# A change to a kernel

A Trainium2 kernel in raw Bass. Each change is traced through the code before it is run; then its result is given, and at the end why.

## The inputs

From the reference program:

~~~python
kernel_name = 'mk_macaron_d2_jaxref_r8_0b451f'
~~~

The reference program's inputs, by name, type and shape:

~~~text
L0_attn_x: float32 [4, 1024, 128]
L0_attn_w_qkv: float32 [384, 128]
L0_attn_b_qkv: float32 [384]
L0_attn_w_proj: float32 [128, 128]
L0_attn_b_proj: float32 [128]
L0_ffn_router_w: float32 [8, 128]
L0_ffn_w_gate: float32 [8, 256, 128]
L0_ffn_w_up: float32 [8, 256, 128]
L0_ffn_w_down: float32 [8, 128, 256]
L1_attn_Wq: float32 [16, 128, 8]
L1_attn_Wk: float32 [16, 128, 8]
L1_attn_Wv: float32 [16, 128, 8]
L1_attn_gn_weight: float32 [128]
L1_attn_gn_bias: float32 [128]
L1_attn_Wout: float32 [128, 128]
L1_ffn_w_gate: float32 [352, 128]
L1_ffn_w_up: float32 [352, 128]
L1_ffn_w_down: float32 [128, 352]
~~~

## The kernel

This version passes the check below. Parts that the changes do not touch are left out, as marked.

~~~python
import concourse.bass as bass
from concourse import mybir
from contextlib import ExitStack
F32 = mybir.dt.float32
F32R = mybir.dt.float32r
BF16 = mybir.dt.bfloat16
I32 = mybir.dt.int32
ALU = mybir.AluOpType
ACT = mybir.ActivationFunctionType
AX = mybir.AxisListType
P = 128
BATCH, SEQ, C = 4, 1024, 128
TOKENS = BATCH * SEQ
TILES = TOKENS // P
GT = 4
GROUPS = TILES // GT
GW = GT * P
BANK = 512
# ... lines 19 to 23 left out
HEADS, HD = 16, 8
BT = SEQ // P
ATT_SCALE = HD ** -0.5
PARTS = 3
JH = 4
HG = HEADS // JH
AG = BATCH * HG
SLOTS = 3
# ... lines 32 to 34 left out
INNER, FB = 352, 16
NB_C, NB_I = C // FB, INNER // FB
CHUNKS = [(lo, min(P, INNER - lo)) for lo in range(0, INNER, P)]
GU_TILES = -(-2 * INNER // P)
class Chain:
# ... lines 40 to 43 left out
    def __call__(self, ins):
        self.mark(ins)
        self.eng.wait_ge(self.sem, self.base + self.k)
    def mark(self, ins):
        self.k += 1
        ins.then_inc(self.sem, 1)
def stage_sems(ctx, nc, name, sems):
    return {s: ctx.enter_context(nc.semaphore(f"{name}_{s}")) for s in sems.split()}
def macaron(nc, a, out):
    ctx = ExitStack()
    with ctx:
        def sb(name, shape, dt=F32):
            return ctx.enter_context(nc.sbuf_tensor(name, shape, dt))
        x = sb("x", [P, TILES, C])
        stats = sb("stats", [P, TILES, 6])
        mean = sb("mean", [P, TILES])
        rstd = sb("rstd", [P, TILES])
        ln_a, ln_b, ln_c = (sb(f"ln_{k}", [P, GT]) for k in "abc")
        ln_half, ln_minus, ln_perc, ln_eps = (sb(f"ln_{k}", [P, GT]) for k in ("half", "minus", "perc", "eps"))
        minus_half = sb("minus_half", [P, TILES])
        neg_magic = sb("neg_magic", [P, 1])
        ident = sb("ident", [P, P])
        xn = sb("xn", [P, 2, GW])
        PS = ctx.enter_context(nc.psum_tensor("PS", [P, 8 * BANK], F32))
        def bank(n, count=1):
            return PS[:, n * BANK:(n + count) * BANK]
# ... lines 70 to 76 left out
        xT_hi = sb("xT_hi", [P, 2 * GW], F32R)
        xT_lo = sb("xT_lo", [P, 2 * GW], F32R)
        plane = sb("plane", [P, TOKENS])
        xT, V = plane, plane[:, :].rearrange("p (t c) -> p t c", c=C)
# ... lines 81 to 86 left out
        largest, mult = (sb(f"r_{k}", [P, 2, TILES]) for k in ("largest", "mult"))
        shared = sb("shared", [P, 4096])
        sg = shared[:, 0:1024].rearrange("p (n w) -> p n w", n=2)
        h = shared[:, 1024:3072].rearrange("p (n w) -> p n w", n=4)
        xTf = shared[:, 3072:4096].rearrange("p (n w) -> p n w", n=2)
        OC = shared
        probs = sb("probs", [P, 2, JH, GW])
# ... lines 94 to 98 left out
        b_qk = sb("b_qk", [P, 2])
        b_v = sb("b_v", [P, C])
        b_proj = sb("b_proj", [P, C])
        ident_b = sb("ident_b", [P, P], BF16)
        QS, ROOM = SLOTS * 2 * STRIPS * SEQ, 20480
        qk_all = sb("qk_all", [P, ROOM], BF16)
        qs = qk_all[:, 0:QS].rearrange("p (s k j w) -> p s k j w", s=SLOTS, k=2, j=STRIPS)
        parts = qk_all[:, QS:QS + 4 * PARTS * GW].rearrange("p (u i k w) -> p u i k w", u=2, i=PARTS, k=2)
        Vg = sb("Vg", [P, 2, BT, JH, 32])
        SC = sb("SC", [P, 2, SEQ])
        compact_sums = sb("compact_sums", [P, HEADS * SEQ // P])
        OTs = sb("OTs", [P, SEQ])
        neg = sb("neg", [P, JH * BT])
        neg_half = [sb(f"neg_half{h}", [P, 2, STRIPS, STRIPS * BT]) for h in range(2)]
        neg_r = sb("neg_r", [P, 2, JH * BT])
        neg_p = sb("neg_p", [P, PARTS, JH * BT], BF16)
        negT = sb("negT", [PARTS * JH * BT, P], BF16)
        space = qk_all[:, :].bitcast(F32)
        taken = [0]
        def carve(n):
            taken[0] += n
            assert taken[0] <= ROOM // 2
            return space[:, taken[0] - n:taken[0]]
# ... lines 122 to 135 stand in the diff
        rxn, rxT, qd, kd = (carve(2 * P).rearrange("p (u w) -> p u w", u=2) for _ in range(4))
        pj = carve(8 * P).rearrange("p (u w) -> p u w", u=2)
        kT, vs = pj[:, :, P:2 * P], pj[:, :, 3 * P:4 * P]
        qm, vm = (carve(2 * JH * P).rearrange("p (u j w) -> p u j w", u=2, j=JH) for _ in range(2))
        rtmp, state = carve(P), carve(P)
        ro, cn = carve(2 * SEQ), carve(SEQ)
        rst = carve(12).rearrange("p (a k) -> p a k", k=3)
        moments, gm, gvar, grstd = carve(2), carve(4), carve(1), carve(1)
        pd = shared[:, 0:HG * JH * P].rearrange("p (g j l) -> p g j l", g=HG, j=JH)
        kconst = probs[:, :, :, :].rearrange("p a j w -> p (a j w)")
        at = [0]
        def const(n):
            at[0] += n
            return kconst[:, at[0] - n:at[0]]
        k_decay, k_row, k_col = const(HEADS * P), const(JH), const(JH * C).rearrange("p (j c) -> p j c", j=JH)
        k_qd, k_kd, k_blk, k_avg, k_g128 = const(P), const(C), const(C), const(C), const(1)
        wret = sb("wret", [P, 3 * C])
        wout = sb("wout", [P, C])
        gn = sb("gn", [P, 2])
        ld = stage_sems(ctx, nc, "ld", "fp4 ret wret x_first x_rest w wd small ident half att ones ident_b whi wlo stored")
        ln = stage_sems(ctx, nc, "ln", "stats link rstd")
        moe = {n: stage_sems(ctx, nc, f"moe{n}", "xn xT_ps xT hi lo logit_ps logits shifted exped gates gu silu0 silu h y x_acc")
               for n in (0, 2)}
# ... lines 159 to 165 stand in the diff
        dve_step = ctx.enter_context(nc.semaphore("dve_step"))
        sums = nc.dram_tensor("sums", (BATCH, HEADS, SEQ), F32, kind="Internal").ap()
        inverse = nc.dram_tensor("inverse", (BATCH, HEADS, SEQ), F32, kind="Internal").ap()
        split = nc.dram_tensor("split", (2, PARTS, BATCH, C, SEQ), BF16, kind="Internal").ap()
        block = ctx.enter_context(nc.Block())
        E_LAST = GROUPS * EXPERTS
        def wait(eng, sem, value):
            if not isinstance(value, int) or value > 0:
                eng.wait_ge(sem, value)
        def more(g, ahead=1):
            return not isinstance(g, int) or g + ahead < GROUPS
        def later(g, first):
            return not isinstance(g, int) or g >= first
        def rolled(eng, turn):
            turn(0, 0)
            turn(1, 1)
            with eng.Fori(2, GROUPS - 3, 2) as g0:
                turn(g0, 0)
                turn(g0 + 1, 1)
            turn(GROUPS - 2, 0)
            turn(GROUPS - 1, 1)
        def ln_stats(dve, g):
            for j in range(GT):
# ... lines 189 to 191 left out
        def ln_finish(pool, n, g):
# ... lines 193 to 200 left out
            tt(mean[:, bass.ds(g * GT, GT)], ln_a[:, :], (ln_minus if n in (3, 5) else ln_half)[:, :], ALU.mult)
# ... lines 202 to 206 left out
            last = tt(rstd[:, bass.ds(g * GT, GT)], ln_c[:, :], minus_half[:, 0:GT], ALU.pow)
            last.then_inc(ln["rstd"], 1)
            pool.wait_ge(ln["rstd"], n * GROUPS + g + 1)
        def normalise(dve, dst, n, g, done):
            t = g * GT
            dve.wait_ge(ln["rstd"], n * GROUPS + g + 1)
            for j in range(GT):
                last = dve.tensor_scalar(dst[:, j * P:(j + 1) * P], x[:, t + j, :], mean[:, bass.ds(t + j, 1)],
                                         rstd[:, bass.ds(t + j, 1)], ALU.subtract, ALU.mult)
            last.then_inc(done, 1)
# ... lines 217 to 221 left out
        def moe_tokens(dve, n, g):
            wait(dve, moe[n]["xT_ps"], g - 1)
            normalise(dve, xn[:, g % 2, :], n, g, moe[n]["xn"])
        def moe_transposes(pe, n, g, b):
            s = moe[n]
            pe.wait_ge(s["xn"], g + 1)
            wait(pe, s["xT"], g)
            for j in range(GT):
                last = pe.transpose(bank(b)[:, j * P:(j + 1) * P], xn[:, g % 2, j * P:(j + 1) * P], ident[:, :])
            last.then_inc(s["xT_ps"], 1)
        def moe_copy(act, n, g, b):
            act.wait_ge(moe[n]["xT_ps"], g + 1)
            act.activation(xT[:, g * GW:(g + 1) * GW], bank(b), ACT.Copy).then_inc(moe[n]["xT"], 1)
        def moe_logits(pe, n, g, b):
            s = moe[n]
            pe.wait_ge(s["xT"], g + 1)
            wait(pe, s["logits"], g)
            for j in range(GT):
                t = g * GT + j
                last = pe.matmul(bank(b)[:, j * EXPERTS:(j + 1) * EXPERTS], xT[:, t * P:(t + 1) * P], wr[:, :],
                                 start=True, stop=True)
            last.then_inc(s["logit_ps"], 1)
        def moe_scores(dve, n, g, b):
            s = moe[n]
# ... lines 246 to 248 left out
        def moe_high(act, n, g):
            s = moe[n]
            act.wait_ge(s["xT"], g + 1)
            act.activation(xT_hi[:, bass.ds(g % 2 * GW, GW)], xT[:, bass.ds(g * GW, GW)], ACT.Copy).then_inc(s["hi"], 1)
        def moe_low(pool, n, g):
            s = moe[n]
            pool.wait_ge(s["hi"], g + 1)
            pool.tensor_tensor(xT_lo[:, bass.ds(g % 2 * GW, GW)], xT[:, bass.ds(g * GW, GW)],
                               xT_hi[:, bass.ds(g % 2 * GW, GW)].bitcast(F32), ALU.subtract).then_inc(s["lo"], 1)
        def moe_exp(act, n, part):
            t = (slice(0, HEAD[n] * GT), slice(HEAD[n] * GT, TILES))[part]
            act.wait_ge(moe[n]["shifted"], part + 1)
            act.activation(shifted[:, :, t, :], shifted[:, :, t, :], ACT.Exp).then_inc(moe[n]["exped"], 1)
        def route(dve, chain, n, part, done):
            s = moe[n]
# ... lines 264 to 268 left out
            K, X = ([v[:, k, t, :] for k in range(2)] for v in (kept, shifted))
# ... lines 270 to 272 left out
            chain.mark(dve.tensor_reduce(m[0], S, AX.X, ALU.max))
            chain(dve.tensor_scalar(A.bitcast(I32), S.bitcast(I32), 0x7FFFFFFF, None, ALU.bitwise_and))
            yield
            chain.mark(dve.tensor_tensor(F, A, b(m[0]), ALU.max))
            chain.mark(dve.tensor_tensor(X[0], S, b(m[0]), ALU.subtract))
            chain.mark(dve.tensor_tensor(O1, S, b(m[0]), ALU.is_equal))
            chain(dve.tensor_tensor(D, b(m[0]), S, ALU.subtract))
            yield
            chain.mark(dve.scalar_tensor_tensor(K[0], F, JITTER, D, ALU.mult, ALU.is_ge))
            chain(dve.tensor_tensor(O1, O1, R, ALU.mult))
            chain(dve.tensor_reduce(tops, O1, AX.X, ALU.max))
            yield
            chain(dve.tensor_tensor(O1, R, b(tops), ALU.is_equal))
            chain(dve.tensor_scalar(M, O1, -1.0, 1.0, ALU.mult, ALU.add))
            yield
            chain(dve.tensor_tensor(M, M, S, ALU.mult))
            chain(dve.scalar_tensor_tensor(M, O1, MASKED, M, ALU.mult, ALU.add))
            yield
            chain(dve.tensor_reduce(m[1], M, AX.X, ALU.max))
            dve.tensor_tensor(X[1], M, b(m[1]), ALU.subtract).then_inc(s["shifted"], 1)
            yield
            chain.mark(dve.tensor_tensor(F, A, b(m[1]), ALU.max))
            chain.mark(dve.tensor_tensor(O2, M, b(m[1]), ALU.is_equal))
            chain(dve.tensor_tensor(D, b(m[1]), S, ALU.subtract))
            yield
            chain.mark(dve.scalar_tensor_tensor(K[1], F, JITTER, D, ALU.mult, ALU.is_ge))
            chain(dve.tensor_tensor(O2, O2, R, ALU.mult))
            yield
            chain(dve.tensor_reduce(tops, O2, AX.X, ALU.max))
            chain(dve.tensor_tensor(O2, R, b(tops), ALU.is_equal))
            yield
            dve.wait_ge(s["exped"], part + 1)
            for k in range(2):
                chain.mark(dve.tensor_tensor(X[k], X[k], K[k], ALU.mult))
            dve.wait_ge(chain.sem, chain.base + chain.k)
            yield
            for k in range(2):
                chain.mark(dve.tensor_reduce(mu[k], X[k], AX.X, ALU.add))
            dve.wait_ge(chain.sem, chain.base + chain.k)
            yield
            for k in range(2):
                chain.mark(dve.reciprocal(mu[k], mu[k]))
            dve.wait_ge(chain.sem, chain.base + chain.k)
            yield
            chain.mark(dve.scalar_tensor_tensor(G, O1, 0.5, b(mu[0]), ALU.mult, ALU.mult))
            chain(dve.scalar_tensor_tensor(O2, O2, 0.5, b(mu[1]), ALU.mult, ALU.mult))
            dve.tensor_tensor(G, G, O2, ALU.add).then_inc(done, 1)
            yield
        def moe_pe(pe, n):
            s = moe[n]
            def gate_up(g, e, ready):
                for f in range(FCH):
                    w = slice((e * FCH + f) * P, (e * FCH + f + 1) * P)
                    if ready is not None:
                        pe.wait_ge(s["h"], ready + f)
                    for lhs_hi, lhs_lo, b in ((wg_hi, wg_lo, f), (wu_hi, wu_lo, 2 + f)):
                        hi, lo = (t[:, bass.ds(g % 2 * GW, GW)] for t in (xT_hi, xT_lo))
                        pe.matmul(bank(b), lhs_hi[:, w], hi, start=True, stop=False)
                        pe.matmul(bank(b), lhs_hi[:, w], lo, start=False, stop=False)
                        last = pe.matmul(bank(b), lhs_lo[:, w], hi, start=False, stop=True)
                    last.then_inc(s["gu"], 1)
# ... lines 334 to 343 left out
            def first_group():
                left = None
                for e in range(EXPERTS):
                    if e + 1 < EXPERTS:
                        if n == 0 and (e + 1) % 2 == 0:
                            pe.wait_ge(ld["wlo"], e + 3)
                        gate_up(0, e + 1, FCH * e + 1)
                    else:
                        pe.wait_ge(s["lo"], 2)
                        gate_up(1, 0, FCH * e + 1)
# ... lines 354 to 371 left out
                    if n == 2 and e == 2:
                        pe.wait_ge(s["xT"], FRONTS[2][2][0] + 1)
                        att_project(pe, GROUPS - 1, 6)
            def group(g, last_group):
                for e in range(EXPERTS):
                    q = g * EXPERTS + e + 1
                    if e + 1 < EXPERTS:
                        gate_up(g, e + 1, FCH * (q - 1) + 1)
                    elif not last_group:
                        pe.wait_ge(s["lo"], g + 2)
                        gate_up(g + 1, 0, FCH * (q - 1) + 1)
# ... lines 383 to 400 left out
            gate_up(0, 0, None)
# ... lines 402 to 408 left out
        def moe_act(act, n):
            s = moe[n]
            def group(g, last_group):
                for e in range(EXPERTS):
                    q = g * EXPERTS + e
                    for f in range(FCH):
                        act.wait_ge(s["gu"], FCH * q + f + 1)
                        wait(act, s["h"], FCH * q)
                        act.activation(sg[:, f, :], bank(f), ACT.Silu).then_inc(s["silu"], 1)
# ... lines 418 to 445 left out
            act.activation(sg[:, 0, 0:1], ident[:, 0:1], ACT.Silu).then_inc(s["silu0"], 1)
            act.wait_ge(s["silu0"], 1)
# ... lines 448 to 454 left out
        def moe_pool(pool, n):
            s = moe[n]
# ... lines 457 to 479 left out
            if n == 0:
                pool.wait_ge(s["lo"], GROUPS)
                pool.wait_ge(ld["ident"], 16)
                pool.tensor_copy(ident_b[:, :], ident[:, :]).then_inc(ld["ident_b"], 1)
# ... lines 484 to 497 left out
        def moe_dve(dve, chain, n, beside=iter(())):
            s = moe[n]
            def hidden(q, e):
                for f in range(FCH):
                    dve.wait_ge(s["silu"], FCH * q + f + 1)
# ... lines 503 to 526 left out
            def first_group():
                rest = route(dve, chain, n, 1, s["gates"])
                for e in range(EXPERTS):
# ... lines 530 to 540 left out
                    if n == 2 and e == 1:
                        att_reciprocals(dve, BATCH - 1, GW, SEQ)
# ... lines 543 to 549 left out
                    for _ in range({0: (0, 0, 0, 0, 3, 3, 3, 4), 2: (0, 0, 0, 0, 0, 0, 9, 4)}[n][e]):
# ... lines 551 to 561 left out
            for _ in range(9):
                next(head)
            hidden(0, 0)
            for _ in head:
                pass
# ... lines 567 to 602 left out
        def prep_tokens(dve, p):
            wait(dve, att["xT_ps"], p - 1)
            normalise(dve, xn[:, p % 2, :], 1, p, att["xn"])
        def prep_tokens_late(pool, p):
            s, k = att, p - BESIDE
            rows = slice(p * GT, (p + 1) * GT)
            to = xn[:, p % 2, :].rearrange("p (t c) -> p t c", c=C)
            pool.wait_ge(s["xT_ps"], p - 1)
            pool.wait_ge(ln["rstd"], GROUPS + p + 1)
            pool.tensor_tensor(to, x[:, rows, :], mean[:, rows].unsqueeze(2).to_broadcast([P, GT, C]),
                               ALU.subtract).then_inc(s["centred"], 1)
            pool.wait_ge(s["centred"], k + 1)
            pool.tensor_tensor(to, to, rstd[:, rows].unsqueeze(2).to_broadcast([P, GT, C]),
                               ALU.mult).then_inc(s["xn_late"], 1)
        def prep_transposes(pe, p):
            s = att
            if p < BESIDE:
                pe.wait_ge(s["xn"], p + 1)
# ... lines 621 to 623 left out
            for j in range(GT):
                last = pe.transpose(bank(6)[:, j * P:(j + 1) * P], xn[:, p % 2, j * P:(j + 1) * P], ident[:, :])
            last.then_inc(s["xT_ps"], 1)
# ... lines 627 to 639 left out
        def prep_copy(act, p):
            s = att
            act.wait_ge(s["xT_ps"], p + 1)
            wait(act, s["v_ps"], p - 1)
            act.activation(xTf[:, p % 2, :], bank(6), ACT.Copy).then_inc(s["xTf"], 1)
        def prep_evacuate(act, p):
            s = att
            wait(act, s["rest1"], p - 1)
            for k, (done, b) in enumerate((("q_ps", 7), ("k_ps", 6))):
                act.wait_ge(s[done], p + 1)
                act.activation(qkf[:, p % 2, k, :], bank(b), ACT.Identity, bias=b_qk[:, k:k + 1]).then_inc(s["qkf_half"], 1)
        def prep_v_copy(act, p):
            s = att
            act.wait_ge(s["v_ps"], p + 1)
            act.wait_ge(moe[0]["lo"], GROUPS)
# ... lines 655 to 678 left out
        def prep_store(sp, p):
            s, b, u = att, p // 2, p % 2
            sp.wait_ge(s["parts"], p + 1)
            for k in range(2):
                sp.dma_start(split[k, :, b:b + 1, :, u * GW:(u + 1) * GW].rearrange("i o c w -> (o c) i w"),
# ... lines 684 to 702 left out
        def att_sp(sp):
            s = att
            def outputs(r, lo, hi, done):
                b, hg = r // HG, r % HG
                for j in range(JH):
                    rows = slice((hg * JH + j) * HD, (hg * JH + j + 1) * HD)
                    sp.dma_start(OC[rows, b * SEQ + lo:b * SEQ + hi], OTs[j * 32:j * 32 + HD, lo:hi]).then_inc(done, 16)
# ... lines 710 to 716 left out
            def compact_wide(r, lo, hi, done):
                sp.wait_ge(s["evac"], 2 * r + hi // GW)
                outputs(r, lo, hi, done)
                for j in range(JH):
                    rows = slice((r % HG * JH + j) * HD, (r % HG * JH + j + 1) * HD)
                    sp.dma_start(SC[rows, 1, lo:hi], OTs[j * 32 + HD:j * 32 + 2 * HD, lo:hi]).then_inc(done, 16)
# ... lines 723 to 768 left out
            compact_wide(AG - 1, 0, GW, s["moved"])
            compact_wide(AG - 1, GW, SEQ, s["moved_last"])
# ... lines 771 to 777 left out
        def att_pe(pe):
            s = att
            def score(number, b, group, m):
                t, pair, half, slot = m // 4, m // 2 % 2, m % 2, group % SLOTS
                wait(pe, s["read"], number - 1)
                for strip in range(STRIPS):
                    at = slice(strip * STRIP, strip * STRIP + STRIP_ROWS)
                    last = pe.matmul(bank(b + strip), qs[at, slot, 0, pair, t * P:(t + 1) * P],
                                     qs[at, slot, 1, pair, half * GW:(half + 1) * GW], start=True, stop=True)
                last.then_inc(s["filled"], 1)
            def scoreT(r, n, pair):
                half, kt, slot = n // BT, n % BT, r % SLOTS
                for strip in range(STRIPS):
# ... lines 791 to 793 left out
                    pe.matmul(bank(RING_AT + use % RING), qs[rows, slot, 1, pair, kt * P:(kt + 1) * P],
                              qs[rows, slot, 0, pair, half * GW:(half + 1) * GW], start=True, stop=True).then_inc(s["scoredT"], 1)
            def values(r, n):
                half, kt = n // BT, n % BT
# ... lines 798 to 800 left out
                if kt == 0:
                    wait(pe, s["evac"], 2 * r + half)
# ... lines 803 to 806 left out
            def turn(i, first, second, third):
# ... lines 808 to 813 left out
                for n in range(STEPS):
                    m = LEAD_TILES + 2 * n
                    if second and n == 0:
                        pe.wait_ge(s["neg_rows"], NEG_ROWS * i)
                        if i == 1:
                            pe.wait_ge(moe[0]["x_acc"], E_LAST + 1)
# ... lines 820 to 861 left out
        def att_act(act):
            s = att
            def exps(r, n, pair):
                if pair == 0:
                    wait(act, s["pv"], STEPS * r + n - 1)
                for strip in range(STRIPS):
                    use = 64 * r + 4 * n + STRIPS * pair + strip
                    act.wait_ge(s["scoredT"], use + 1)
                    act.activation(probs[:, n % 2, STRIPS * strip + pair, :], bank(RING_AT + use % RING), ACT.Exp,
                                   scale=ATT_SCALE).then_inc(s["exped"], 1)
            def evacuate(r, half):
                act.wait_ge(s["pv"], STEPS * r + BT * (half + 1))
                wait(act, s["moved"], MOVED * r)
                act.activation(OTs[:, half * GW:(half + 1) * GW], bank(7), ACT.Copy).then_inc(s["evac"], 1)
# ... lines 876 to 917 left out
        def att_dve(dve, chain):
            s = att
            def maximum(i, m):
# ... lines 921 to 924 left out
                dve.tensor_reduce(neg_half[m % 2][:, i % 2, :, at], bank(use_bank(i, m), 2).rearrange("p (s w) -> p s w", s=STRIPS),
                                  AX.X, ALU.max, negate=True).then_inc(s["read"], 1)
# ... lines 927 to 959 left out
            att_reciprocals(dve, BATCH - 1, 0, GW)
            for g in range(TAIL_GROUPS - 4, HEAD[2]):
                moe_scores(dve, 2, g, LOGITS[2])
        def att_pool(pool):
# ... lines 964 to 968 left out
            def fill(r):
                wait(pool, s["pv"], STEPS * (r - 1))
                src = V[:, r // HG * BT:(r // HG + 1) * BT, r % HG * JH * HD:(r % HG + 1) * JH * HD]
                pool.wait_ge(s["V"], 2 * (r // HG + 1))
                pool.tensor_copy(Vg[:, r % 2, :, :, 0:HD], src.rearrange("p t (j d) -> p t j d", d=HD)).then_inc(s["Vg"], 1)
# ... lines 974 to 986 left out
            pool.wait_ge(s["xn"], BESIDE)
            pool.wait_ge(s["xn_late"], GROUPS - BESIDE)
            def split_max(i):
# ... lines 990 to 995 left out
                for k, step in enumerate(steps):
                    step().then_inc(s["neg_step"], 1)
# ... lines 998 to 1005 left out
                pool.tensor_tensor(outputs, outputs, SC[:, b // (BATCH - 1), lo:hi], ALU.mult).then_inc(s["on"], 1)
# ... lines 1007 to 1026 left out
            normalised(BATCH - 1, BATCH, 0, GW)
            moe_low(pool, 2, 1)
            ln_finish(pool, 2, GROUPS - 2)
            normalised(BATCH - 1, BATCH + 1, GW, SEQ)
# ... lines 1031 to 1033 left out
        def fp4(dve, chain, dst, src, amax, scale, t1, t2, nb, last_mul, prescale=1.0):
            def blocks(v):
                return v.rearrange("p (n k) -> p n k", k=FB)
            def wide(v):
                return v.unsqueeze(2).to_broadcast([v.shape[0], nb, FB])
            chain(dve.tensor_reduce(amax, blocks(src), AX.X, ALU.max, apply_absolute_value=True))
            yield
            chain(dve.tensor_scalar(scale, amax, 1.0 / 6.0, 1e-12, ALU.mult, ALU.max))
            yield
            chain(dve.reciprocal(amax, scale))
            yield
            chain(dve.tensor_scalar(amax, amax, DOWN, None, ALU.mult))
            yield
            if prescale != 1.0:
                chain(dve.tensor_scalar(scale, scale, prescale, None, ALU.mult))
                yield
            chain(dve.tensor_tensor(blocks(t1), blocks(src), wide(amax), ALU.mult))
            yield
            chain(dve.tensor_scalar(t2.bitcast(I32), t1.bitcast(I32), 0x7F800000, None, ALU.bitwise_and))
            yield
            chain(dve.tensor_scalar(t2, t2, 1.0, MAGIC, ALU.max, ALU.mult))
            yield
            chain(dve.tensor_tensor(t1, t1, t2, ALU.add))
            yield
            chain(dve.tensor_tensor(t1, t1, t2, ALU.subtract))
            yield
            last_mul(blocks(dst), blocks(t1), wide(scale))
        def fp4_weight_steps(dve, chain):
            dve.wait_ge(ld["fp4"], 48)
            for dst, src, nb, pre in ((wgu_q, wgu_raw, GU_TILES * NB_C, 1.0), (wdn_q, wdn_raw, NB_I, 0.5)):
                n = nb * FB
                yield from fp4(dve, chain, dst, src, amax[:, 0:nb], fscale[:, 0:nb], ft1[:, 0:n], ft2[:, 0:n], nb,
                               lambda o, i0, i1: dve.tensor_tensor(o, i0, i1, ALU.mult).then_inc(fw["q"], 1), pre)
                yield
        def fp4_weights_act(act):
            s = fw
            act.wait_ge(s["t_ps"], 1)
            for half in range(2):
                n = half * INNER, (half + 1) * INNER
                last = act.activation(wguT[:, n[0]:n[1]], PS[:, n[0]:n[1]], ACT.Copy)
            last.then_inc(s["t"], 1)
            act.wait_ge(s["t_ps"], 2)
            for c, (lo, n) in enumerate(CHUNKS):
                last = act.activation(wdT[0:n, c, :], bank(3)[0:n, c * P:(c + 1) * P], ACT.Copy)
            last.then_inc(s["t"], 1)
        def fp4_weights_pe(pe):
            s = fw
            pe.wait_ge(s["q"], 1)
            for t in range(GU_TILES):
                n = min(P, 2 * INNER - t * P)
                last = pe.transpose(PS[:, t * P:t * P + n], wgu_q[0:n, t * P:(t + 1) * P], ident[0:n, 0:n])
            last.then_inc(s["t_ps"], 1)
            pe.wait_ge(s["q"], 2)
            for c, (lo, n) in enumerate(CHUNKS):
                last = pe.transpose(bank(3)[0:n, c * P:(c + 1) * P], wdn_q[:, lo:lo + n], ident[:, :])
            last.then_inc(s["t_ps"], 1)
        EXPONENT = 0x7F800000
        def q_blocks(v):
# ... lines 1092 to 1106 stand in the diff
        def q_round(dve, link, code, step):
            link(dve.scalar_tensor_tensor(code, step, MAGIC, code, ALU.add, ALU.subtract))
# ... lines 1109 to 1119 stand in the diff
            q_rounding_step(act, tstep).then_inc(ffn["t_step"], 1)
        def ffn_tokens_round(dve, link, n, g):
            c = done_groups(n) + g
            dve.wait_ge(ffn["t_step"], c + 1)
            q_round(dve, link, tcode, tstep).then_inc(ffn["t_code"], 1)
# ... lines 1125 to 1134 stand in the diff
        def ffn_hidden_round(dve, link, n, g):
            c = done_groups(n) + g
            dve.wait_ge(ffn["h_step"], c + 1)
# ... lines 1138 to 1174 stand in the diff
                dve.tensor_tensor(xs, bank(7), xs, ALU.add).then_inc(s["added"], 1)
            ffn_tokens_round(dve, link, n, 0)
            for _ in ffn_tokens(dve, link, n, 1):
                pass
# ... lines 1179 to 1189 stand in the diff
                if g > 0:
                    add(g - 1)
                if n == 3 and g > 1:
                    dve.wait_ge(s["added"], c0 + g - 1)
                    ln_stats(dve, g - 2)
            if n == 3:
                dve.wait_ge(s["added"], c0 + GROUPS - 1)
                ln_stats(dve, GROUPS - 2)
            add(GROUPS - 1)
            dve.wait_ge(s["added"], c0 + GROUPS)
            if n == 3:
                ln_stats(dve, GROUPS - 1)
        def ffn_pool(pool, n):
            s = ffn
            for g in range(GROUPS):
                c = done_groups(n) + g
                if n == 3 and g > 2:
                    ln_finish(pool, 4, g - 3)
                pool.wait_ge(s["h_code"], c + 1)
                wait(pool, s["hT_ps"], 3 * c)
                pool.tensor_tensor(q_blocks(hq), q_blocks(hcode), q_wide(fscale, GT * NB_I), ALU.mult).then_inc(s["hq"], 1)
            if n == 3:
                for g in range(GROUPS - 3, GROUPS):
                    ln_finish(pool, 4, g)
        def ffn_act(act, n):
            s = ffn
            c0 = done_groups(n)
            def hiddenT(r, c):
                lo, w = CHUNKS[c]
                act.wait_ge(s["hT_ps"], 3 * (c0 + r) + c + 1)
                wait(act, s["y"], c0 + r)
# ... lines 1221 to 1256 stand in the diff
            s = ffn
# ... lines 1258 to 1281 stand in the diff
                else:
                    pe.wait_ge(s["hT"], 3 * (c0 + r) + 1)
                for j in range(GT):
                    last = pe.transpose(bank(6 + c % 2)[0:w, j * P:(j + 1) * P],
                                        hq[:, j * INNER + lo:j * INNER + lo + w], ident[:, :])
                last.then_inc(s["hT_ps"], 1)
            def down(r):
                pe.wait_ge(s["hT"], 3 * (c0 + r + 1))
                for j in range(GT):
                    for c, (lo, w) in enumerate(CHUNKS):
                        last = pe.matmul(bank(7)[:, j * P:(j + 1) * P], hqT[0:w, c, j * P:(j + 1) * P], wdT[0:w, c, :],
# ... lines 1293 to 1310 stand in the diff
        Y_CHUNKS = range(3, 7)
        STATES = BT - 1
        NORM_LINKS, STATE_LINKS = 9, BT - 2
        RET_ADDED = (BATCH - 1) * len(Y_CHUNKS) + 2
        CHUNKS_ALL = BATCH * BT
        def batches(eng, batch):
            batch(0, False, False)
            with eng.Fori(1, BATCH - 1) as b:
                batch(b, True, False)
            batch(BATCH - 1, True, True)
        def outputs_of(b):
            return b % 2 * SEQ
        def ret_pe(pe):
            s = ret
            def transposeT(k, u):
                pe.wait_ge(s["xn"], k + 1)
                wait(pe, s["pj"], k - 1)
                pe.transpose(bank(4 + u)[:, 0:P], rxn[:, u, :], ident[:, :]).then_inc(s["xT_ps"], 1)
            def project(k, u):
                pe.wait_ge(s["xT"], k + 1)
                o = bank(4 + u)
                pe.matmul(o[:, 0:P], wret[:, 0:C], rxT[:, u, :], start=True, stop=True)
                pe.matmul(o[:, P:2 * P], wret[:, C:2 * C], rxT[:, u, :], start=True, stop=True)
# ... lines 1334 to 1380 left out
            for half in range(2):
                for j in range(GT):
                    t = half * GT + j
                    last = pe.matmul(bank(2 * half)[:, j * P:(j + 1) * P], cn[:, t * P:(t + 1) * P], wout[:, :],
                                     start=True, stop=True)
                last.then_inc(s["y"], 1)
        def ret_act(act):
            s = ret
            def chunk_in(k, u):
                act.wait_ge(s["xT_ps"], k + 1)
                act.activation(rxT[:, u, :], bank(4 + u)[:, 0:P], ACT.Copy).then_inc(s["xT"], 1)
# ... lines 1392 to 1402 left out
        def ret_pool(pool):
# ... lines 1404 to 1420 left out
            for half in range(2):
                ln_finish(pool, 5, (BATCH - 1) * 2 + half)
        def ret_dve(dve, chain):
            s = ret
            own = Chain(dve, s["step"])
            def norm(k, u):
                wait(dve, s["xT_ps"], k - 1)
                dve.tensor_scalar(rxn[:, u, :], x[:, k, :], mean[:, bass.ds(k, 1)], rstd[:, bass.ds(k, 1)],
                                  ALU.subtract, ALU.mult).then_inc(s["xn"], 1)
# ... lines 1430 to 1438 left out
            def group_moments(b):
                dve.wait_ge(s["o"], (b + 1) * BT)
                dve.wait_ge(s["o_ps"], (b + 1) * BT)
                for half in range(2):
                    last = dve.bn_stats(rst[:, 2 * half:2 * half + 2, :].rearrange("p a k -> p (a k)"),
                                        ro[:, bass.ds(outputs_of(b) + half * GW, GW)])
                own(last)
                own(dve.tensor_tensor(gm[:, :], rst[:, :, 1], rst[:, :, 1], ALU.mult))
                dve.tensor_reduce(moments[:, 0:1], rst[:, :, 1], AX.X, ALU.add)
                own(dve.scalar_tensor_tensor(gm[:, :], gm[:, :], SEQ / 4.0, rst[:, :, 2], ALU.mult, ALU.add))
                dve.tensor_reduce(moments[:, 1:2], gm[:, :], AX.X, ALU.add).then_inc(s["moments"], 1)
# ... lines 1450 to 1462 left out
            def batch(b, beside, final):
                own.turn(b * STATE_LINKS + ((b - 1) * NORM_LINKS if beside else 0))
                for c in range(BT):
                    k, u = b * BT + c, c % 2
                    if not (final and c >= BT - 2):
                        if (c + 2) % GT == 0:
                            dve.wait_ge(ln["rstd"], 4 * GROUPS + b * (BT // GT) + (c + 2) // GT + 1)
# ... lines 1470 to 1473 left out
                    for g in range(HG):
                        dve.wait_ge(s["scoreT"], HG * k + g + 1)
                        dve.tensor_tensor(pd[:, g, :, :].rearrange("p j l -> p (j l)"), bank(g), k_decay[:, g * GW:(g + 1) * GW],
# ... lines 1477 to 1505 left out
            dve.wait_ge(ln["rstd"], 4 * GROUPS + 1)
# ... lines 1507 to 1516 left out
            for half in range(2):
                dve.wait_ge(s["y"], half + 1)
                xs = x[:, bass.ds(b * BT + half * GT, GT), :].rearrange("p t c -> p (t c)")
                dve.tensor_tensor(xs, bank(2 * half), xs, ALU.add).then_inc(s["added"], 1)
            dve.wait_ge(s["added"], RET_ADDED)
            for half in range(2):
                ln_stats(dve, b * 2 + half)
        @block.sync
        def _(sp):
            head = HEAD[0] * GT
            sp.dma_start(x[:, 0:head, :], a["x"][0:head * P, :].rearrange("(t p) c -> p t c", p=P)).then_inc(ld["x_first"], 16)
            sp.dma_start(ident[:, :], a["ident"]).then_inc(ld["ident"], 16)
# ... lines 1529 to 1545 left out
            sp.dma_start(wgu_raw[0:2 * INNER - full, full:full + C], a["w_gu"][full:2 * INNER, :]).then_inc(ld["fp4"], 16)
# ... lines 1547 to 1552 left out
            for first, last in pieces:
                sp.wait_ge(ffn["added"], GROUPS + last)
                sp.dma_start(out[first * GW:last * GW, :].rearrange("(t p) c -> p t c", p=P),
# ... lines 1556 to 1558 left out
        def _(pool):
            pool.memset(minus_half[:, :], -0.5).then_inc(ld["half"], 1)
            pool.memset(neg_magic[:, :], -MAGIC).then_inc(ld["half"], 1)
            for tile, value in ((ln_half, 0.5), (ln_minus, -0.5), (ln_perc, 1.0 / C), (ln_eps, LN_EPS)):
                pool.memset(tile[:, :], value).then_inc(ld["half"], 1)
            pool.wait_ge(ld["half"], 6)
# ... lines 1565 to 1572 left out
        def _(act):
# ... lines 1574 to 1581 left out
        def _(dve):
# ... lines 1583 to 1588 left out
            link = Chain(dve, ffn["link"])
            def ahead():
                yield from fp4_weight_steps(dve, chain)
                yield from ffn_first(dve, 3, link)
            steps = ahead()
            moe_dve(dve, chain, 2, steps)
            for _ in steps:
                pass
            ffn_dve(dve, link, 3)
            ret_dve(dve, chain)
            for _ in ffn_first(dve, 5, link):
                pass
            ffn_dve(dve, link, 5)
        @block.tensor
        def _(pe):
            pe.wait_ge(ld["ident"], 16)
# ... lines 1605 to 1615 left out
def kernel(**inputs):
    import numpy as np
    import concourse.bacc as bacc
    from concourse import mybir as _mybir
    from concourse.bass_utils import run_bass_kernel_spmd as run
# ... lines 1621 to 1625 left out
    arrays = {
# ... lines 1627 to 1631 left out
        "ident": np.eye(P, dtype=np.float32),
# ... lines 1633 to 1663 left out
~~~

## The check

Each version is built for the chip and then run in the instruction-level simulator with its race detector on. The run must end, and the outputs must be finite and agree with the reference within bounds. A version can fail by a data race, a semaphore race, a deadlock, NaN or inf, wrong values, a read of memory that it has not written, or a refusal by the build. The simulator fills memory that was never written with NaN and refuses most reads of bytes that still belong to an earlier tile.

## Change 1, to the kernel above

~~~diff
--- before.py
+++ after.py
@@ -122,14 +122,16 @@
         wguT = sb("wguT", [P, 2 * INNER])
         wdT = sb("wdT", [P, len(CHUNKS), C])
         HW = GT * INNER
-        fxn, xq, xqT, tcode, tstep = (carve(GW) for _ in range(5))
+        xq, xqT, tcode, tstep = (carve(GW) for _ in range(4))
+        fxn = xn
         hraw, ft1, ft2, hq = (carve(HW) for _ in range(4))
         hcode, hstep = ft1, ft2
         hqT = carve(len(CHUNKS) * GW).rearrange("p (c w) -> p c w", c=len(CHUNKS))
-        tmax, tscale = carve(GT * NB_C), carve(GT * NB_C)
-        amax, fscale = carve(GT * NB_I), carve(GT * NB_I)
+        NB_T = GT * NB_C
+        largest_all, scale_all = carve(NB_T + GT * NB_I), carve(NB_T + GT * NB_I)
+        tmax, tscale, amax, fscale = largest_all[:, 0:NB_T], scale_all[:, 0:NB_T], largest_all[:, NB_T:], scale_all[:, NB_T:]
         assert GT * NB_I >= GU_TILES * NB_C
-        fsg = shared[:, 0:3 * INNER].rearrange("p (u w) -> p u w", u=3)
+        fsg = shared[:, 0:GT * INNER].rearrange("p (u w) -> p u w", u=2)
         wgu_raw, wgu_q = hraw[:, 0:GU_TILES * P], hq[:, 0:GU_TILES * P]
         wdn_raw, wdn_q = hqT[:, 0, :][:, 0:INNER], hqT[:, 1, :][:, 0:INNER]
         taken[0] = 0
@@ -159,7 +161,7 @@
         att = stage_sems(ctx, nc, "att", "xn centred xn_late xT_ps xTf q_ps k_ps qkf_half v_ps v_raw qkf rest1 part2 parts V to_dram0 to_dram1 strips filled read neg_step "
                     "neg_p neg_rows scoredT exped pad Vg pv evac moved sums inverse spread moved_last rec on proj biased added neg")
         fw = stage_sems(ctx, nc, "fw", "zero q t_ps t")
-        ffn = stage_sems(ctx, nc, "ffn", "link centred xn t_exp t_step t_code xq xT_ps xT gu silu0 silu h "
+        ffn = stage_sems(ctx, nc, "ffn", "link centred xn xn_first t_exp t_step t_code xq xT_ps xT gu silu0 silu h "
                     "h_exp h_step h_code hq hT_ps hT y added")
         ret = stage_sems(ctx, nc, "ret", "step xn xT_ps xT proj pj masked vm scoreT decayed state o_ps o update moments "
                     "averaged gvar grstd cn y added")
@@ -1092,15 +1094,14 @@
             return v.rearrange("p (n k) -> p n k", k=FB)
         def q_wide(v, nb):
             return v.unsqueeze(2).to_broadcast([P, nb, FB])
-        def q_exponents(dve, link, src, code, step, amax, scale, nb, done):
-            link(dve.tensor_reduce(amax, q_blocks(src), AX.X, ALU.max, apply_absolute_value=True))
-            yield
+        def q_largest(dve, src, amax):
+            return dve.tensor_reduce(amax, q_blocks(src), AX.X, ALU.max, apply_absolute_value=True)
+        def q_inverse(dve, link, amax, scale):
             link(dve.tensor_scalar(scale, amax, 1.0 / 6.0, 1e-12, ALU.mult, ALU.max))
             link(dve.reciprocal(amax, scale))
-            yield
             link(dve.tensor_scalar(amax, amax, DOWN, None, ALU.mult))
+        def q_codes(dve, link, src, code, step, amax, nb, done):
             link(dve.tensor_tensor(q_blocks(code), q_blocks(src), q_wide(amax, nb), ALU.mult))
-            yield
             dve.tensor_scalar(step.bitcast(I32), code.bitcast(I32), EXPONENT, None, ALU.bitwise_and).then_inc(done, 1)
         def q_rounding_step(act, step):
             return act.activation(step, step, ACT.Relu, bias=neg_magic[:, 0:1], scale=MAGIC)
@@ -1109,11 +1110,20 @@
             return dve.scalar_tensor_tensor(code, step, MAGIC, code, ALU.add, ALU.subtract)
         def done_groups(n):
             return 0 if n == 3 else GROUPS
+        def normalised_groups(n):
+            return 0 if n == 3 else GROUPS - 1
         def ffn_tokens(dve, link, n, g):
             c = done_groups(n) + g
-            dve.wait_ge(ffn["xn"], c + 1)
+            if g == 0:
+                dve.wait_ge(ffn["xn_first"], done_groups(n) // GROUPS + 1)
+            else:
+                dve.wait_ge(ffn["xn"], normalised_groups(n) + g)
             wait(dve, ffn["xq"], c)
-            yield from q_exponents(dve, link, fxn, tcode, tstep, tmax, tscale, GT * NB_C, ffn["t_exp"])
+            link(q_largest(dve, fxn[:, g % 2, :], tmax))
+            yield
+            q_inverse(dve, link, tmax, tscale)
+            yield
+            q_codes(dve, link, fxn[:, g % 2, :], tcode, tstep, tmax, NB_T, ffn["t_exp"])
             yield
         def ffn_tokens_step(act, n, g):
             act.wait_ge(ffn["t_exp"], done_groups(n) + g + 1)
@@ -1125,10 +1135,20 @@
             dve.wait_ge(ffn["t_code"], c + 1)
             wait(dve, ffn["xT_ps"], c)
             dve.tensor_tensor(q_blocks(xq), q_blocks(tcode), q_wide(tscale, GT * NB_C), ALU.mult).then_inc(ffn["xq"], 1)
-        def ffn_hidden(dve, link, n, g):
-            wait(dve, ffn["hq"], done_groups(n) + g)
-            for _ in q_exponents(dve, link, hraw, hcode, hstep, amax, fscale, GT * NB_I, ffn["h_exp"]):
-                pass
+        def ffn_codes(dve, link, n, g, tokens):
+            c = done_groups(n) + g
+            if tokens < GROUPS:
+                dve.wait_ge(ffn["xn"], normalised_groups(n) + tokens)
+                dve.wait_ge(ffn["xq"], done_groups(n) + tokens)
+                link.mark(q_largest(dve, fxn[:, tokens % 2, :], tmax))
+            link(q_largest(dve, hraw, amax))
+            wait(dve, ffn["hq"], c)
+            if tokens < GROUPS:
+                q_inverse(dve, link, largest_all, scale_all)
+                q_codes(dve, link, fxn[:, tokens % 2, :], tcode, tstep, tmax, NB_T, ffn["t_exp"])
+            else:
+                q_inverse(dve, link, amax, fscale)
+            q_codes(dve, link, hraw, hcode, hstep, amax, GT * NB_I, ffn["h_exp"])
         def ffn_hidden_step(act, n, g):
             act.wait_ge(ffn["h_exp"], done_groups(n) + g + 1)
             q_rounding_step(act, hstep).then_inc(ffn["h_step"], 1)
@@ -1138,37 +1158,43 @@
             q_round(dve, link, hcode, hstep).then_inc(ffn["h_code"], 1)
         def ffn_normalise(act, n, g):
             c = done_groups(n) + g
-            wait(act, ffn["t_exp"], c)
+            wait(act, ffn["t_exp"], c - 1)
             act.wait_ge(ln["rstd"], n * GROUPS + g + 1)
             for j in range(GT):
-                last = act.activation(fxn[:, j * P:(j + 1) * P], x[:, g * GT + j, :], ACT.Identity,
+                last = act.activation(fxn[:, g % 2, j * P:(j + 1) * P], x[:, g * GT + j, :], ACT.Identity,
                                       bias=mean[:, g * GT + j:g * GT + j + 1])
             last.then_inc(ffn["centred"], 1)
             act.wait_ge(ffn["centred"], c - done_groups(n) // GROUPS)
             for j in range(GT):
-                last = act.activation(fxn[:, j * P:(j + 1) * P], fxn[:, j * P:(j + 1) * P], ACT.Identity,
+                last = act.activation(fxn[:, g % 2, j * P:(j + 1) * P], fxn[:, g % 2, j * P:(j + 1) * P], ACT.Identity,
                                       scale=rstd[:, g * GT + j:g * GT + j + 1])
             last.then_inc(ffn["xn"], 1)
         def ffn_first(dve, n, link):
             wait(dve, ffn["t_exp"], done_groups(n))
+            if n == 3:
+                dve.wait_ge(moe[2]["xT_ps"], GROUPS)
             dve.wait_ge(ln["rstd"], n * GROUPS + 1)
             for j in range(GT):
-                last = dve.tensor_scalar(fxn[:, j * P:(j + 1) * P], x[:, j, :], mean[:, j:j + 1], rstd[:, j:j + 1],
+                last = dve.tensor_scalar(fxn[:, 0, j * P:(j + 1) * P], x[:, j, :], mean[:, j:j + 1], rstd[:, j:j + 1],
                                          ALU.add, ALU.mult)
-            last.then_inc(ffn["xn"], 1)
+            last.then_inc(ffn["xn_first"], 1)
             yield
             yield from ffn_tokens(dve, link, n, 0)
-        def ffn_slot(n, g, j):
-            return (GT * (done_groups(n) + g) + j) % 3
+        PAIRS, PW = GT // 2, 2 * INNER
+        def ffn_pieces(half, jj):
+            to, end, src = half * PW + jj * INNER, half * PW + (jj + 1) * INNER, half * INNER
+            while to < end:
+                w = min(end, (to // BANK + 1) * BANK) - to
+                yield to, src, w
+                to, src = to + w, src + w
         def ffn_dve(dve, link, n):
             s = ffn
             c0 = done_groups(n)
             def products(g):
-                for j in range(GT):
-                    u = ffn_slot(n, g, j)
-                    dve.wait_ge(s["silu"], (c0 + g) * GT + j + 1)
-                    dve.tensor_tensor(hraw[:, j * INNER:(j + 1) * INNER], fsg[:, u, :],
-                                      bank(2 * u + 1)[:, 0:INNER], ALU.mult).then_inc(s["h"], 1)
+                for k in range(PAIRS):
+                    dve.wait_ge(s["silu"], (c0 + g) * PAIRS + k + 1)
+                    dve.tensor_tensor(hraw[:, k * PW:(k + 1) * PW], fsg[:, k, :], bank(3 * k, 3)[:, PW:2 * PW],
+                                      ALU.mult).then_inc(s["h"], 1)
             def add(g):
                 dve.wait_ge(s["y"], c0 + g + 1)
                 xs = x[:, g * GT:(g + 1) * GT, :].rearrange("p t c -> p (t c)")
@@ -1179,11 +1205,8 @@
             ffn_tokens_round(dve, link, n, 1)
             for g in range(GROUPS):
                 products(g)
-                dve.wait_ge(s["h"], (c0 + g + 1) * GT)
-                if g + 2 < GROUPS:
-                    for _ in ffn_tokens(dve, link, n, g + 2):
-                        pass
-                ffn_hidden(dve, link, n, g)
+                dve.wait_ge(s["h"], (c0 + g + 1) * PAIRS)
+                ffn_codes(dve, link, n, g, g + 2)
                 if g + 2 < GROUPS:
                     ffn_tokens_round(dve, link, n, g + 2)
                 ffn_hidden_round(dve, link, n, g)
@@ -1221,36 +1244,35 @@
                 act.activation(hqT[0:w, c, :], bank(6 + c % 2)[0:w, :], ACT.Copy).then_inc(s["hT"], 1)
             def tokensT(g):
                 act.wait_ge(s["xT_ps"], c0 + g + 1)
-                wait(act, s["gu"], (c0 + g) * GT)
+                wait(act, s["gu"], (c0 + g) * PAIRS)
                 act.activation(xqT, bank(6), ACT.Copy).then_inc(s["xT"], 1)
-            def silu(g, js):
-                for j in js:
-                    u = ffn_slot(n, g, j)
-                    act.wait_ge(s["gu"], (c0 + g) * GT + j + 1)
-                    wait(act, s["h"], (c0 + g) * GT + j - 2)
-                    act.activation(fsg[:, u, :], bank(2 * u)[:, 0:INNER], ACT.Silu).then_inc(s["silu"], 1)
+            def silu(g):
+                for k in range(PAIRS):
+                    act.wait_ge(s["gu"], (c0 + g) * PAIRS + k + 1)
+                    wait(act, s["h"], (c0 + g - 1) * PAIRS + k + 1)
+                    act.activation(fsg[:, k, :], bank(3 * k, 3)[:, 0:PW], ACT.Silu).then_inc(s["silu"], 1)
+            ffn_normalise(act, n, 1)
             ffn_tokens_step(act, n, 0)
-            ffn_normalise(act, n, 1)
+            ffn_normalise(act, n, 2)
+            tokensT(0)
             ffn_tokens_step(act, n, 1)
-            tokensT(0)
-            act.activation(fsg[:, ffn_slot(n, 0, 0), 0:1], ident[:, 0:1], ACT.Silu).then_inc(s["silu0"], 1)
+            act.activation(fsg[:, 0, 0:1], ident[:, 0:1], ACT.Silu).then_inc(s["silu0"], 1)
             act.wait_ge(s["silu0"], c0 // GROUPS + 1)
-            silu(0, (0, 1, 2))
-            ffn_normalise(act, n, 2)
+            silu(0)
+            tokensT(1)
             for g in range(GROUPS):
-                silu(g, (3,))
+                if g + 1 < GROUPS:
+                    silu(g + 1)
                 if g > 0:
                     for c in range(len(CHUNKS)):
                         hiddenT(g - 1, c)
-                if g + 1 < GROUPS:
-                    tokensT(g + 1)
                 if g + 2 < GROUPS:
                     ffn_tokens_step(act, n, g + 2)
                 ffn_hidden_step(act, n, g)
-                if g + 1 < GROUPS:
-                    silu(g + 1, (0, 1, 2))
                 if g + 3 < GROUPS:
                     ffn_normalise(act, n, g + 3)
+                if g + 2 < GROUPS:
+                    tokensT(g + 2)
             for c in range(len(CHUNKS)):
                 hiddenT(GROUPS - 1, c)
         def ffn_pe(pe, n):
@@ -1258,24 +1280,26 @@
             c0 = done_groups(n)
             def tokens(g):
                 pe.wait_ge(s["xq"], c0 + g + 1)
-                wait(pe, s["hT"], 3 * (c0 + max(g - 1, 0)))
+                wait(pe, s["hT"], 3 * (c0 + max(g - 2, 0)))
+                wait(pe, s["xT"], c0 + g)
                 for j in range(GT):
                     last = pe.transpose(bank(6)[:, j * P:(j + 1) * P], xq[:, j * P:(j + 1) * P], ident[:, :])
                 last.then_inc(s["xT_ps"], 1)
-            def gate_up(g, js):
-                for j in js:
-                    u = ffn_slot(n, g, j)
-                    pe.wait_ge(s["xT"], c0 + g + 1)
-                    wait(pe, s["h"], (c0 + g) * GT + j - 2)
-                    for half in range(2):
-                        last = pe.matmul(bank(2 * u + half)[:, 0:INNER], xqT[:, j * P:(j + 1) * P],
-                                         wguT[:, half * INNER:(half + 1) * INNER], start=True, stop=True)
+            def gate_up(g):
+                pe.wait_ge(s["xT"], c0 + g + 1)
+                for k in range(PAIRS):
+                    wait(pe, s["h"], (c0 + g - 1) * PAIRS + k + 1)
+                    for j in range(2):
+                        for half in range(2):
+                            for to, src, w in ffn_pieces(half, j):
+                                last = pe.matmul(bank(3 * k, 3)[:, to:to + w], xqT[:, (2 * k + j) * P:(2 * k + j + 1) * P],
+                                                 wguT[:, src:src + w], start=True, stop=True)
                     last.then_inc(s["gu"], 1)
             def hiddenT(r, c):
                 lo, w = CHUNKS[c]
                 pe.wait_ge(s["hq"], c0 + r + 1)
                 if c == 0:
-                    pe.wait_ge(s["xT"], c0 + min(r + 2, GROUPS))
+                    pe.wait_ge(s["xT"], c0 + min(r + 3, GROUPS))
                     wait(pe, s["hT"], 3 * (c0 + r))
                 elif c == 1:
                     wait(pe, s["added"], c0 + r)
@@ -1293,18 +1317,17 @@
                                          start=(c == 0), stop=(c == len(CHUNKS) - 1))
                 last.then_inc(s["y"], 1)
             tokens(0)
-            gate_up(0, (0, 1, 2))
+            gate_up(0)
+            tokens(1)
             for g in range(GROUPS):
-                gate_up(g, (3,))
+                if g + 1 < GROUPS:
+                    gate_up(g + 1)
                 if g > 0:
                     for c in range(len(CHUNKS)):
                         hiddenT(g - 1, c)
-                if g + 1 < GROUPS:
-                    tokens(g + 1)
-                if g > 0:
                     down(g - 1)
-                if g + 1 < GROUPS:
-                    gate_up(g + 1, (0, 1, 2))
+                if g + 2 < GROUPS:
+                    tokens(g + 2)
             for c in range(len(CHUNKS)):
                 hiddenT(GROUPS - 1, c)
             down(GROUPS - 1)
~~~

### Trace

1. The diff, hunk by hunk.
 - Carving: `fxn` becomes `xn` ([P,2,GW]). `xq`…`hqT` move down by 512 floats. `tmax/amax` and `tscale/fscale` become slices of two joined buffers. `fsg` becomes two slots of 704.
 - Semaphores: `xn_first` is added.
 - Quantiser: it is split into `q_largest`, `q_inverse` and `q_codes`.
 - `ffn_tokens` and `ffn_codes`: new waits, and one joined inverse.
 - `ffn_normalise` and `ffn_first`: slot `g % 2`, with changed waits.
 - `ffn_pieces`, `products`: pairs of tiles in banks 0-2 and 3-5.
 - ACT and PE: new loop orders, with `xT`, `hT`, `gu` and `h` waits recounted.

2. Space and aliases. The carve total is 4*512 + 4*1408 + 3*512 + 2*(32+88) = 9456 floats, under ROOM//2 = 10240. The joined buffers start at 9216, above the retention carve, which ends near 7450. `wgu_raw` moves from 2560 to 2048. If STRIPS is 2, as `64 * r + 4 * n` implies, both places lie in slot 1 of `qs`. The load's wait is left out.

3. Retention overlap. `rxn` and `rxT` (0..512) now lie on `xq` instead of the old `fxn`. Does PE still read `xq` when DVE writes `rxn`? DVE ends `ffn_dve` with `dve.wait_ge(s["added"], c0 + GROUPS)`. The adds need `y`, which PE signals after all token transposes, and matmuls complete in program order. Backwards, `tcode/tstep` (1024..2048) lie on `pj`. DVE writes them after `dve.wait_ge(s["added"], RET_ADDED)`, which follows PE's last `y`. Both directions close.

4. `xn` as `fxn`, n=3. `ffn_first` writes slot 0 on DVE after `moe[2]["xT_ps"] >= 8`, so every MoE transpose has read. ACT's group 1 writes slot 1 with `wait(act, ffn["t_exp"], 0)`, which is no wait. Is group 7 of MoE 2 still being transposed from slot 1? `moe_copy` runs on ACT and waits `xT_ps >= g + 1`, and ACT must copy group 7 before MoE work completes; ScalarE's queue is strict FIFO. The `rstd` wait adds the same order. Closed.

5. Slot reuse. Group g overwrites what group g-2 left, and t_exp number c0+g-1 = c-1 marks that group read. n=3, g=3 waits 2, which group 1 supplies. n=5, g=1 has c=9 and waits 8, group 7 of n=3. g=2 waits 9, group 0 of n=5. The read in `q_largest` is followed by a `link` wait that covers the mark, and `q_codes` links its `tensor_tensor` before the increment. Closed.

6. Counts. ACT increments `xn` seven times per layer. n=3 waits 1..7, and n=5 waits 7+g = 8..14. `xn_first` waits are 1 and 8//8+1 = 2. `centred` for n=5, g=1 waits 9-1 = 8, after the seven of n=3. All agree.

7. `ffn_codes`, g=0, tokens=2: it waits `xn >= 2`, which ACT's groups 1 and 2 supply, and `xq >= 2`, which rounds 0 and 1 supply. `link.mark` then `link` waits for both maxima before `q_inverse` reads 120 columns. `scale_all` holds `fscale`, which Pool reads for `hq`; the write follows `wait(dve, ffn["hq"], c)`. `tscale` is read by the `xq` product, covered by the `xq` wait. For tokens=8 only `amax/fscale` are inverted. The first use of `fscale` and `amax` for weights takes 48 columns, within 88.

8. PSUM pieces. Half 0, jj=0: 0..352. Half 0, jj=1: 352..512 (source 0) and 512..704 (source 160). Half 1, jj=0: 704..1024 (source 352) and 1024..1056 (source 672). Half 1, jj=1: 1056..1408. None crosses a bank. Several `start=True` pieces share a bank; does one destroy another? The Trainium skill's PSUM page states that the flag clears bits, not data, and each piece is one complete matmul, so no partial sum is lost. Columns match: gates for tile 2k+j at j*352, ups at 704+j*352, product at k*704+j*352.

9. Bank conflicts. ACT reads 0..704 (banks 3k, 3k+1), and DVE reads 704..1408 (3k+1, 3k+2) after `silu`. PE rewrites after `h >= (c0+g-1)*2+k+1`, the matching product of g-1. At n=5, g=0 these are 15 and 16, already reached. `fsg[:, k]` is guarded by the same number. `fsg` slot 1 overlaps the MoE `h` (1024..1408); ACT writes it after `gu`, which PE issues after its MoE matmuls. `silu0` on `fsg[0]` comes after `ffn_tokens_step(act, n, 1)`, which needs DVE past `moe_dve`.

10. Start-up order, n=3. ACT: N1, step 0, N2 (t_exp 1), T0, step 1, silu(0), T1. DVE: round 0 needs step 0; tokens(1) needs N1; round 1 needs step 1, which follows T0; T0 needs PE `tokens(0)` and only `xq` 1. PE: tokens(0), gate_up(0), tokens(1) with `xT >= 1` and `xq >= 2`. ACT's T1 needs `gu >= 2`, from gate_up(0). No cycle.

11. Trip g=0. PE gate_up(1) needs `xT` 2 and `h` 1, 2; DVE products(0) need only silu(0). ACT then does silu(1), step 2, hidden step 0, N3 (t_exp 2), T2. DVE round 2 needs step 2. PE tokens(2) needs `xq` 3, `xT` 2. ACT T2 needs `gu >= 4`, already supplied. It advances.

12. Trip g=1. hiddenT(0,0) waits `xT >= 3`: bank 6 has been emptied by T2. Chunk 2 waits for chunk 0's copy; chunk 1 in bank 7 waits `added >= 0`. down(0) waits `hT >= 3`. tokens(3) waits `hT >= 3*(3-2) = 3` and `xT >= 3`, so bank 6 is free. ACT does silu(2), the three hidden copies, step 3, T3 in PE's order. At g=2 hiddenT(1,1) waits `added >= 1`, which DVE's add(0) at the end of its g=1 trip gives, needing `y` 1 from down(0). No cycle.

13. Last trips. r=5, 6 and 7 all wait `xT >= 8` (`min(r + 3, GROUPS)`). T7 runs at g=5, before hiddenT(5) at g=6. g=7 has no gate_up; hiddenT(6), down(6), then 7 follow. For n=5, tokens(0) waits `hT >= 24` and `xT >= 8`, both complete, and `xq >= 9` comes after `ret_dve`.

14. Interleaving with MoE. `ffn_first` yields once fewer than before in its token part. The lines that advance `beside` are left out; the final `for _ in steps: pass` drains any remainder. The position of the `rstd` wait among the yields is unchanged. Whether `PAIRS` or `PW` has another hidden meaning cannot be seen.

15. Weighing. No printed line leaves an access unordered, a count short or a cycle. The riskiest new access is ACT writing `xn` slot 1 for group 1 without a `t_exp` wait. It is closed by ACT's own earlier `act.wait_ge(moe[n]["xT_ps"], g + 1)` and the `rstd` wait. The remaining risk lies in hidden lines: the weight-load wait and the stepping of `beside`. The forecast is a pass.

Verdict before the run: it passes the check (chance of passing: 86 in 100).

### Result

The version passed the check. It also gave the right result on a Trainium2 chip.

## Why change 1 passed

A near version failed with a semaphore race:

~~~text
SemaphoreRace: DVE (I-10338) waits for semaphore $197 ffn_xn >= 9, which can be met by Activation (I-5609) (incremented it to 9) and also by DVE (I-10336) (incremented it to 10): on hardware the wait may pass after either.
~~~

From that version to this one:

~~~diff
--- before.py
+++ after.py
@@ -162,5 +162,5 @@
                     "neg_p neg_rows scoredT exped pad Vg pv evac moved sums inverse spread moved_last rec on proj biased added neg")
         fw = stage_sems(ctx, nc, "fw", "zero q t_ps t")
-        ffn = stage_sems(ctx, nc, "ffn", "link centred xn t_exp t_step t_code xq xT_ps xT gu silu0 silu h "
+        ffn = stage_sems(ctx, nc, "ffn", "link centred xn xn_first t_exp t_step t_code xq xT_ps xT gu silu0 silu h "
                     "h_exp h_step h_code hq hT_ps hT y added")
         ret = stage_sems(ctx, nc, "ret", "step xn xT_ps xT proj pj masked vm scoreT decayed state o_ps o update moments "
@@ -1111,7 +1111,12 @@
         def done_groups(n):
             return 0 if n == 3 else GROUPS
+        def normalised_groups(n):
+            return 0 if n == 3 else GROUPS - 1
         def ffn_tokens(dve, link, n, g):
             c = done_groups(n) + g
-            dve.wait_ge(ffn["xn"], c + 1)
+            if g == 0:
+                dve.wait_ge(ffn["xn_first"], done_groups(n) // GROUPS + 1)
+            else:
+                dve.wait_ge(ffn["xn"], normalised_groups(n) + g)
             wait(dve, ffn["xq"], c)
             link(q_largest(dve, fxn[:, g % 2, :], tmax))
@@ -1134,5 +1139,5 @@
             c = done_groups(n) + g
             if tokens < GROUPS:
-                dve.wait_ge(ffn["xn"], done_groups(n) + tokens + 1)
+                dve.wait_ge(ffn["xn"], normalised_groups(n) + tokens)
                 dve.wait_ge(ffn["xq"], done_groups(n) + tokens)
                 link.mark(q_largest(dve, fxn[:, tokens % 2, :], tmax))
@@ -1173,5 +1178,5 @@
                 last = dve.tensor_scalar(fxn[:, 0, j * P:(j + 1) * P], x[:, j, :], mean[:, j:j + 1], rstd[:, j:j + 1],
                                          ALU.add, ALU.mult)
-            last.then_inc(ffn["xn"], 1)
+            last.then_inc(ffn["xn_first"], 1)
             yield
             yield from ffn_tokens(dve, link, n, 0)
~~~

The place most likely to break is the count on `ffn["xn"]` at the start of the second layer. The old kernel had DVE's `ffn_first` and ACT's `ffn_normalise` on one semaphore. It was safe there because `wait(act, ffn["t_exp"], c)` held ACT's group 1 (c = 9) until DVE had finished group 0.

The change doubles `fxn` and relaxes this to `c - 1` = 8, which layer 3 already supplies. ACT's group 1 may then finish before DVE's group 0.

In the near version both incremented `xn`, and DVE waited for `c + 1` = 9. The message says so: Activation (I-5609) can take it to 9 and DVE (I-10336) to 10. Likely these are the last writes of group 1 and group 0. The wait meant to cover slot 0 could be met by slot 1.

Here `last.then_inc(ffn["xn_first"], 1)` gives DVE its own count, waited at 1 and 2. `xn` has ACT alone, seven per layer, and is waited at `normalised_groups(n) + g`: 1 to 7, then 8 to 14. The rule, that an increment which a wait does not count must not be able to meet it, comes from the message. By the Trainium skill's VectorE page a same-engine read directly after the write, with no semaphore between, can be stale, and here the wait could be met by Activation's increment, so the near version could read stale data on a chip (not run).

The trace in hindsight. The forecast was right. Steps 5 and 6 decided it: the slot waits and the separate counts 1 to 7 and 8 to 14 hold when recounted. Step 6 checks totals but does not say why `xn_first` must exist: with `t_exp` relaxed to `c - 1`, two engines on one semaphore could reach 9 in either order. Step 4's "The `rstd` wait adds the same order" is unsupported: that wait is for 3*8+1+1 = 26, group 1's statistics, and no printed line ties it to group 7's transpose; step 15 repeats it. Steps 2, 4 and 14 rest on left-out lines (the weight-load wait, the placing of `moe_copy`, the stepping of `beside`). The pass settles those doubts for the simulator, and the chip run gave the right result.

To carry over. When a second buffer slot lets one engine's wait be relaxed, check each semaphore that two engines increment: the relaxed wait may have been the only thing ordering their increments, and correct totals alone do not show it.
